# A change to a kernel

A Trainium2 kernel in raw Bass. Each change is traced through the code before it is run; then its result is given, and at the end why.

## The inputs

From the reference program:

~~~python
kernel_name = 'mk_dlrm_tower_d1_rec_r8_28bdd8'
~~~

The reference program's inputs, by name, type and shape:

~~~text
r_dense_t: float32 [512, 256]
ids: int32 [512, 26]
tbl_0: float32 [1250, 64]
tbl_1: float32 [12500, 64]
tbl_2: float32 [12500, 64]
tbl_3: float32 [1250, 64]
tbl_4: float32 [12500, 64]
tbl_5: float32 [1250, 64]
tbl_6: float32 [1250, 64]
tbl_7: float32 [1000, 64]
tbl_8: float32 [1250, 64]
tbl_9: float32 [1250, 64]
tbl_10: float32 [1000, 64]
tbl_11: float32 [1250, 64]
tbl_12: float32 [1250, 64]
tbl_13: float32 [1000, 64]
tbl_14: float32 [1000, 64]
tbl_15: float32 [125000, 64]
tbl_16: float32 [125000, 64]
tbl_17: float32 [1000, 64]
tbl_18: float32 [12500, 64]
tbl_19: float32 [1250, 64]
tbl_20: float32 [1250, 64]
tbl_21: float32 [1000, 64]
tbl_22: float32 [125000, 64]
tbl_23: float32 [12500, 64]
tbl_24: float32 [12500, 64]
tbl_25: float32 [1000, 64]
W_top1: float32 [768, 512]
b_top1: float32 [512]
W_top2: float32 [512, 256]
b_top2: float32 [256]
W_top3: float32 [256, 1]
L0_rec_Wd: float32 [128, 256]
L0_rec_gd: float32 [128]
L0_rec_bd: float32 [128]
L0_rec_Ws: float32 [128, 64]
L0_rec_gs: float32 [128]
L0_rec_bs: float32 [128]
L0_rec_Wsi: float32 [32, 26]
L0_rec_gsi: float32 [32]
L0_rec_bsi: float32 [32]
L0_rec_Wl: float32 [512, 528]
L0_rec_gl: float32 [512]
L0_rec_bl: float32 [512]
~~~

## The kernel

This version passes the check below. Parts that the changes do not touch are left out, as marked.

~~~python
from contextlib import ExitStack
import numpy as np
import concourse.bass as bass
from concourse import mybir
ALU = mybir.AluOpType
ACT = mybir.ActivationFunctionType
AX_X = mybir.AxisListType.X
F32 = mybir.dt.float32
BF16 = mybir.dt.bfloat16
I32 = mybir.dt.int32
P = 128
EPS = 1e-5
B = 512
NF = 26
D = 64
E = 128
PR = 32
DENSE = 256
OUT = 512
KEPT = 384
H1 = 512
H2 = 256
GROUP = 128
NG = B // GROUP
TILES = GROUP * NF // P
PAIRS = TILES // 2
HALF = TILES // 2
QS = 16
QUARTERS = GROUP // QS
BLOCKS = QUARTERS // 2
QUAD = 4 * D
ITEMS = 2 * PR + 3
SLOTS = QS // 4
NB = GROUP // 4
KC = PR // 8
ROW_ONE, ROW_S, ROW_XS = 32, 64, 96
ROWS_X = ROW_XS + 1
def span(k):
    return P * k // NF, (P * k + P - 1) // NF
SPANS = [span(k)[1] - span(k)[0] + 1 for k in range(HALF)]
AT = [sum(SPANS[:k]) for k in range(HALF)]
NSPAN = sum(SPANS)
# ... lines 43 to 50 left out
LAST_PAIR = [(QS * NF * (c + 1) - 1) // P for c in range(BLOCKS)]
FIRST_PAIR = [QS * NF * c // P for c in range(BLOCKS)]
STEPS = NG * PAIRS
QUADS = STEPS // 2
QUADS_AHEAD = 3
TICKS = 4
CHUNKS = [3, 0, 1, 2]
START, END = -24, 150
def pairs_at(tick, lag, n=STEPS):
    k, rest = divmod(tick - lag, TICKS)
    return [k] if rest == 0 and 0 <= k < n else []
def quads_at(tick, lag):
    return [k // 2 for k in pairs_at(tick, lag) if k % 2 == 0]
def blocks_at(tick, lag):
    return [BLOCKS * (k // PAIRS) + c for k in pairs_at(tick, lag) for c in range(BLOCKS) if LAST_PAIR[c] == k % PAIRS]
def groups_at(tick, lag, n=NG):
    return [g for g in range(n) if TICKS * PAIRS * (g + 1) + lag == tick]
def gram_entry(p, k):
    i, c = p % PR, KC * (p // PR) + k
    return None if i == c else (i, c) if i > c else (PR - 1 - i, PR - 1 - c)
STACKING = 16 * 4 * 4
ACT_PARTS = [(1, 1), (1, 2), (1, 3), (3, 2), (3, 3)]
POOL_PARTS = [(2, 0), (2, 1), (2, 2), (2, 3)]
DVE_PARTS = [(a, r) for a in range(4) for r in range(4) if (a, r) not in ACT_PARTS + POOL_PARTS]
EARLY = [slice(0, NB // 2), slice(NB // 2, NB - NB // 4)]
LATE = slice(NB - NB // 4, NB)
LATE_LOADS = 13
NTU, NPC = 2, 2
def wait_if_any(eng, semaphore, value):
    if value > 0:
        eng.wait_ge(semaphore, value)
def dlrm_tower(nc, t):
    ctx = ExitStack()
    with ctx:
        def sb(name, shape, dt=F32):
            return ctx.enter_context(nc.sbuf_tensor(name, shape, dt))
        def pb(name, shape):
            return ctx.enter_context(nc.psum_tensor(name, shape, F32))
        def sem(name):
            return ctx.enter_context(nc.semaphore(name))
# ... lines 91 to 105 left out
        T = sb("T", [P, GROUP // 2, ITEMS])
        gram = sb("gram", [P, 2, ITEMS, NB])
        z = [sb(f"z{i}", [P, 2, 4, KC, NB]) for i in range(2)]
        zm = [sb(f"zm{i}", [P, KC, 4, NB]) for i in range(2)]
        zx = [sb(f"zx{i}", [P, 4, NB]) for i in range(2)]
        f_bn = sb("f_bn", [P, 6])
        f_mv = sb("f_mv", [P, 2])
# ... lines 113 to 181 left out
        TU = [pb(f"tu{i}", [P, 512]) for i in range(NTU)]
        PC = [pb(f"pc{i}", [P, QS, PR]) for i in range(NPC)]
        PY = [pb(f"py{i}", [P, QS, PR]) for i in range(2)]
        PZ = pb("pz", [P, 512])
        PZv = PZ[:, 0:SLOTS * ITEMS].rearrange("p (b c) -> p c b", c=ITEMS)
        PF = pb("pf", [P, 512])
        l_ids = sem("l_ids")
# ... lines 189 to 193 left out
        rows_ready = sem("rows_ready")
        gathered = [sem(f"gathered{pair}") for pair in range(STEPS)]
        consts_ready = sem("consts_ready")
        t_done = sem("t_done")
# ... lines 198 to 203 left out
        f_done = sem("f_done")
        tz_done = sem("tz_done")
        m1_done = sem("m1_done")
        m2_done = sem("m2_done")
        m3_done = sem("m3_done")
        x_done = sem("x_done")
        sc_done = sem("sc_done")
        sc_ready = sem("sc_ready")
        xs_done = sem("xs_done")
        xt_done = sem("xt_done")
        w5_done = sem("w5_done")
        d1_done = sem("d1_done")
        embT_ready = sem("embT_ready")
        wc_ready = sem("wc_ready")
        mbd_ready = sem("mbd_ready")
        u_sd_ready = sem("u_sd_ready")
        cs_ready = sem("cs_ready")
        ysq_ready = sem("ysq_ready")
        y_sd_ready = sem("y_sd_ready")
        xcol_ready = sem("xcol_ready")
        gram_ready = sem("gram_ready")
        f_sd_ready = sem("f_sd_ready")
        zT_ready = sem("zT_ready")
        h1_ready = sem("h1_ready")
        h2_ready = sem("h2_ready")
        y_ready = sem("y_ready")
        x_ms_ready = sem("x_ms_ready")
        xT_ready = sem("xT_ready")
        x_sd_ready = sem("x_sd_ready")
        xs_ready = sem("xs_ready")
        zx_xs_ready = sem("zx_xs_ready")
        wl5_ready = sem("wl5_ready")
        d1_ready = sem("d1_ready")
        dve_setup = sem("dve_setup")
        wsT_ready = sem("wsT_ready")
        wbd_ready = sem("wbd_ready")
        wsi_ready = sem("wsi_ready")
        wd_ready = sem("wd_ready")
        bias_ready = sem("bias_ready")
        x_r_ready = sem("x_r_ready")
        x_rows_ready = sem("x_rows_ready")
        wl_ready = sem("wl_ready")
        fold_ready = sem("fold_ready")
        wg_ready = sem("wg_ready")
        multiplied = sem("multiplied")
        u_sum_ready = sem("u_sum_ready")
        u_ms_ready = sem("u_ms_ready")
        u_r_ready = sem("u_r_ready")
        scaled = sem("scaled")
        y_ms_ready = sem("y_ms_ready")
        y_r_ready = sem("y_r_ready")
        T_ready = sem("T_ready")
        f_bn_ready = sem("f_bn_ready")
        f_mv_ready = sem("f_mv_ready")
        f_r_ready = sem("f_r_ready")
        znorm_ready = sem("znorm_ready")
        h1_sum_ready = sem("h1_sum_ready")
        stacked = [sem(f"stacked{i}") for i in range(2)]
        early_stacked = sem("early_stacked")
        late_stacked = sem("late_stacked")
        zx_late_ready = sem("zx_late_ready")
        wl_summed = sem("wl_summed")
        wl_m_ready = sem("wl_m_ready")
        bl_done = sem("bl_done")
        b1_ready = sem("b1_ready")
        flat_done = sem("flat_done")
        f_sq_ready = sem("f_sq_ready")
        var_done = sem("var_done")
        sd_ready = sem("sd_ready")
        dense_sd_ready = sem("dense_sd_ready")
        f_raw_ready = sem("f_raw_ready")
        w1_ready = sem("w1_ready")
        r_row_ready = sem("r_row_ready")
        linear_ready = sem("linear_ready")
        turned = sem("turned")
        merged = sem("merged")
        stored = sem("stored")
        def last_flat(o):
            return PY[CHUNKS.index(o) % 2][:, :, :].rearrange("p b c -> p (b c)")[:, 0:P]
        variance = PY[0][:, :, :].rearrange("p b c -> p (b c)")[:, 2 * P:3 * P]
        def folded(g, a, r, columns):
            at = PR * (a % 2) + KC * r
            of = gram[PR * a:PR * a + PR, g % 2, at:at + KC, columns]
            row, k, column = of.ap
            return bass.AP(of.tensor, of.offset, [row, (NB * (PR - KC - 2 * KC * r), 2), k, column])
        def layer1(g, m):
            return PF[:, P * m:P * m + P] if g < NG - 1 else [*TU, *(c[:, :, :].rearrange("p b c -> p (b c)") for c in PC)][m][:, 0:P]
        def layer2(g, m):
            return PF[:, P * m:P * m + P] if g < NG - 1 else [PF, PZ][m][:, 0:P]
        def layer3(g):
            return PF[0:1, 0:GROUP] if g < NG - 1 else TU[0][0:1, 0:GROUP]
        block = ctx.enter_context(nc.Block())
        @block.sync
        def _(sp):
            sp.dma_start(index_parts[:, :], t["index_parts"]).then_inc(l_ids, 16)
            sp.dma_start(proj_w[:, :], t["proj_w"]).then_inc(l_proj, 16)
            sp.wait_ge(l_ids, 16)
            sp.dma_start(bias9[:, 0:E], t["bs"].partition_broadcast(P)).then_inc(l_nine, 16)
            sp.dma_start(sel9[:, :, :], t["sel9"]).then_inc(l_nine, 16)
            sp.wait_ge(gathered[5], 32)
            for dst, src in ((wl, "wl"), (wlx, "wlx"), (gb, "gb"), (sel, "sel"), (gbsi, "gbsi"), (mask, "mask"),
                             (glbl, "glbl"), (w1, "w1"), (b1, "b1"), (w2, "w2"), (b2, "b2"), (b2_row, "b2_row"), (w3, "w3")):
                sp.dma_start(dst[tuple(slice(None) for _ in dst.shape)], t[src]).then_inc(l_late, 16)
            def stack(g, samples):
                sp.wait_ge(gram_ready, g * QUARTERS + samples.stop // SLOTS)
                wait_if_any(sp, f_done, g - 1)
                for a in range(4):
                    for r in range(4):
                        sp.dma_start(z[g % 2][PR * r:PR * r + PR, :, a, :, samples], folded(g, a, r, samples)).then_inc(stacked[g % 2], 16)
            for g in range(NG - 1):
                stack(g, slice(0, NB))
            sp.wait_ge(y_ready, NG)
            sp.dma_start(t["out"].rearrange("b one -> one b"), y_row[:, :]).then_inc(stored, 16)
            sp.wait_ge(stored, 16)
        @block.gpsimd
        def _(pool):
            pool.memset(eps[:, :], EPS).then_inc(consts_ready, 1)
            pool.memset(ones[:, :], 1.0).then_inc(consts_ready, 1)
            pool.memset(mbd[:, :], 0.0).then_inc(consts_ready, 1)
            pool.memset(T[:, :, ITEMS - 1:ITEMS], 1.0).then_inc(consts_ready, 1)
            pool.memset(fold[:, :, :], 0.0).then_inc(consts_ready, 1)
            pool.memset(foldx[:, :], 0.0).then_inc(consts_ready, 1)
            for i in range(2):
                pool.memset(zx[i][:, :, :], 0.0).then_inc(consts_ready, 1)
            pool.wait_ge(consts_ready, 8)
            for i in range(2):
                pool.memset(zx[i][ROW_ONE:ROW_ONE + 1, :, :], 1.0).then_inc(consts_ready, 1)
            pool.wait_ge(consts_ready, 10)
            def gather(pairs):
                for pair in pairs:
                    g, j = divmod(pair, PAIRS)
                    if pair % 2 == 0:
                        wait_if_any(pool, t_done, pair // 2 + 1 - QUADS_AHEAD)
                    for half in range(2):
                        pool.indirect_dma_start(
                            emb[:, 2 * pair + half, :], None, t["tables"],
                            bass.IndirectOffsetOnAxis(ap=rows_at[:, 2 * g + half, j:j + 1], axis=0),
                        ).then_inc(gathered[pair], 16)
            pool.wait_ge(rows_ready, 1)
            gather(range(STEPS))
            last = NG - 1
            pool.wait_ge(f_done, last - 1)
            for samples in EARLY:
                pool.wait_ge(gram_ready, last * QUARTERS + samples.stop // SLOTS)
                for a in range(4):
                    for r in range(4):
                        i = pool.tensor_copy(z[last % 2][PR * r:PR * r + PR, :, a, :, samples], folded(last, a, r, samples))
                i.then_inc(early_stacked, 1)
            pool.wait_ge(gram_ready, NG * QUARTERS)
            for a, r in POOL_PARTS:
                i = pool.tensor_copy(z[last % 2][PR * r:PR * r + PR, :, a, :, LATE], folded(last, a, r, LATE))
            i.then_inc(late_stacked, 1)
            for a in (2, 3):
                of = gram[PR * a:PR * a + PR, last % 2, :, :]
                pool.tensor_copy(zx[last % 2][0:PR, a, :], of[:, 2 * PR + a % 2, :])
                i = pool.tensor_copy(zx[last % 2][ROW_S:ROW_S + PR, a, :], of[:, ITEMS - 1, :])
            i.then_inc(zx_late_ready, 1)
        @block.tensor
        def _(pe):
            def transposes(i):
                for half in range(2):
                    pe.wait_ge(gathered[2 * i + half], 32)
                    if half == 0:
                        wait_if_any(pe, multiplied, i + 1 - NTU)
                    if half == 0 and i == 0:
                        pe.wait_ge(l_proj, 16)
                    if half == 0 and i == 1:
                        pe.wait_ge(mbd_ready, 1)
                    mm = pe.transpose(TU[i % NTU][:, P * half:P * half + P],
                                      emb[:, 4 * i + 2 * half:4 * i + 2 * half + 2, :].rearrange("p t d -> p (t d)"), ident)
                mm.then_inc(t_done, 1)
            def spread_products(i):
                pe.wait_ge(embT_ready, i + 1)
                if i == 0:
                    pe.wait_ge(mbd_ready, 1)
                for half in range(2):
                    mm = pe.matmul(TU[i % NTU][:, QUAD + P * half:QUAD + P * half + P],
                                   embT[:, i % 2, P * half:P * half + P], mbd[:, :], start=True, stop=True)
                mm.then_inc(v_done, 1)
            def combine(step):
                g, j = divmod(step, PAIRS)
                pe.wait_ge(scaled, (g * PAIRS + j) // 2 + 1)
                if g == 0:
                    pe.wait_ge(wbd_ready, j + 1)
                of = emb[:, 2 * (g * PAIRS + j):2 * (g * PAIRS + j) + 2, :].rearrange("p t d -> p (t d)")
                for c, col, n, at in pieces(j):
                    m = BLOCKS * g + c
                    first = j == FIRST_PAIR[c]
                    if first:
                        wait_if_any(pe, cs_ready, m + 1 - NPC)
                    mm = pe.matmul(PC[m % NPC][:, :, :].rearrange("p b c -> p (b c)")[:, col:col + n], of,
                                   wbd[:, :, :].rearrange("p b c -> p (b c)")[:, at:at + n],
                                   start=first, stop=col + n == QS * PR, skip_group_check=True)
                    if j == LAST_PAIR[c]:
                        mm.then_inc(c_done, 1)
            def project(m):
                pe.wait_ge(cs_ready, m + 1)
                wait_if_any(pe, T_ready, 2 * m)
                if m == 0:
                    pe.wait_ge(bias_ready, 1)
                    pe.wait_ge(wg_ready, 1)
                for half in range(2):
                    at = slice(D * half, D * half + D)
                    pe.matmul(PY[half][:, :, :].rearrange("p b c -> p (b c)"), bias_l[at, :],
                              bias_r[at, :, :].rearrange("p b c -> p (b c)"),
                              start=True, stop=False, skip_group_check=True)
                for half in range(2):
                    at = slice(D * half, D * half + D)
                    mm = pe.matmul(PY[half][:, :, :].rearrange("p b c -> p (b c)"), wg[at, :],
                                   cs[at, m % 2, :, :].rearrange("p b c -> p (b c)"),
                                   start=False, stop=True, skip_group_check=True)
                mm.then_inc(y_done, 1)
            def gram_products(m, half):
                pe.wait_ge(T_ready, 2 * m + half + 1)
                if m % BLOCKS == 0 and half == 0:
                    pe.wait_ge(xcol_ready, m // BLOCKS + 1)
                wait_if_any(pe, gram_ready, 2 * m + half)
                at = QS // 2 * (2 * (m % BLOCKS) + half)
                for b in range(SLOTS):
                    for h in range(2):
                        of = T[:, at + 2 * b + h, :]
                        mm = pe.matmul(PZ[2 * PR * h:2 * PR * h + 2 * PR, ITEMS * b:ITEMS * (b + 1)],
                                       of[:, 0:2 * PR], of, start=True, stop=True)
                mm.then_inc(z_done, 1)
            def flat_layer(g, k):
                if k == 0:
                    pe.wait_ge(merged, g + 1)
                    pe.wait_ge(zx_xs_ready, g + 1)
                    wait_if_any(pe, y_ready, g)
                    if g == 0:
                        pe.wait_ge(d1_ready, H1 // P)
                        pe.wait_ge(wl5_ready, 1)
                        pe.wait_ge(wl_ready, KC + 1)
                if k < KC:
                    pe.matmul(PF[:, :], zm[g % 2][:, k, :, :].rearrange("p a b -> p (a b)"), wl[:, k, :],
                              start=(k == 0), stop=False)
                else:
                    pe.wait_ge(linear_ready, g + 1)
                    pe.matmul(PF[:, :], zx[g % 2][0:ROWS_X, :, :].rearrange("p a b -> p (a b)"), wl5[0:ROWS_X, :],
                              start=False, stop=True).then_inc(f_done, 1)
            def z_transposes(g):
                pe.wait_ge(znorm_ready, g + 1)
                for c in range(KEPT // P):
                    mm = pe.transpose(PF[:, P * c:P * c + P], znorm[:, P * c:P * c + P], ident)
                mm.then_inc(tz_done, 1)
            def last_flat_layer(n):
                o = CHUNKS[n]
                if n == 0:
                    pe.wait_ge(merged, NG + 1)
                wait_if_any(pe, f_raw_ready, n - 1)
                for k in range(KC):
                    pe.matmul(last_flat(o), wl[:, k, P * o:P * o + P], zm[(NG - 1) % 2][:, k, :, :].rearrange("p a b -> p (a b)"),
                              start=(k == 0), stop=False)
                if n == 0:
                    pe.wait_ge(zx_xs_ready, NG)
                    pe.wait_ge(zx_late_ready, 2)
                pe.matmul(last_flat(o), wl5[0:ROWS_X, P * o:P * o + P], zx[(NG - 1) % 2][0:ROWS_X, :, :].rearrange("p a b -> p (a b)"),
                          start=False, stop=True).then_inc(flat_done, 1)
            def square_sums(n):
                o = CHUNKS[n]
                pe.wait_ge(f_sq_ready, n + 1)
                pe.wait_ge(f_raw_ready, OUT // P - 1)
                mm = pe.matmul(variance, ones[:, :], f_sq[:, o, :], start=(n == 0), stop=(n == OUT // P - 1), skip_group_check=True)
                if n == OUT // P - 1:
                    mm.then_inc(var_done, 1)
            def bias_rows():
                pe.wait_ge(l_late, 16 * LATE_LOADS)
                pe.wait_ge(wl5_ready, 1)
                for m in range(H1 // P):
                    for c in range(KEPT // P):
                        mm = pe.matmul(PF[:, m:m + 1], w1[:, c, P * m:P * m + P], glbl[:, 1, c:c + 1],
                                       start=(c == 0), stop=(c == KEPT // P - 1))
                mm.then_inc(bl_done, 1)
            def dense_layer(m):
                if m == 0:
                    pe.wait_ge(b1_ready, 1)
                wait_if_any(pe, d1_ready, m)
                for c in range(DENSE // P):
                    mm = pe.matmul(PF[:, :], w1[:, 3 + c, P * m:P * m + P], denseT[:, c, :],
                                   start=(c == 0), stop=(c == DENSE // P - 1))
                mm.then_inc(d1_done, 1)
            def mlp1(g, m):
                pe.wait_ge(zT_ready, g + 1)
                if g == 0 and m == 0:
                    pe.wait_ge(w1_ready, KEPT // P)
                for c in range(3):
                    mm = pe.matmul(layer1(g, m), w1[:, c, P * m:P * m + P], zT[:, c, :], start=(c == 0), stop=(c == 2))
                if m == H1 // P - 1:
                    mm.then_inc(m1_done, 1)
            def last_mlp1(c):
                pe.wait_ge(f_raw_ready, CHUNKS.index(c) + 1)
                for m in range(H1 // P):
                    pe.matmul(layer1(NG - 1, m), w1[:, c, P * m:P * m + P], f_raw[:, c, :], start=(c == 0), stop=False)
            def last_dense(m):
                pe.wait_ge(dense_sd_ready, m // 2 + 1)
                pe.matmul(layer1(NG - 1, m), ident, dense_sd[:, m, :], start=False, stop=True).then_inc(m1_done, 1)
            def last_bias2():
                pe.wait_ge(sd_ready, 1)
                pe.wait_ge(y_ready, NG - 1)
                for m in range(H2 // P):
                    pe.matmul(layer2(NG - 1, m), b2_row[0:1, P * m:P * m + P], sd[0:1, :], start=True, stop=False)
            def mlp2(g):
                if g < NG - 1:
                    pe.wait_ge(h1_ready, g + 1)
                    for m in range(H2 // P):
                        for c in range(H1 // P):
                            mm = pe.matmul(layer2(g, m), w2[:, c, P * m:P * m + P], h1[:, c, :],
                                           start=(c == 0), stop=(c == H1 // P - 1))
                else:
                    for c in range(H1 // P):
                        pe.wait_ge(h1_ready, g + c + 1)
# ... lines 515 to 518 left out
            def mlp3(g):
                pe.wait_ge(h2_ready, g + 1)
                for c in range(H2 // P):
                    mm = pe.matmul(layer3(g), w3[:, c:c + 1], h2[:, c, :],
                                   start=(c == 0), stop=(c == H2 // P - 1))
                mm.then_inc(m3_done, 1)
            def bias_sums():
                pe.wait_ge(consts_ready, 2)
                pe.wait_ge(wsi_ready, 1)
                pe.matmul(PZ[:, 0:PR], ones[0:NF, :], wsi_rows[0:NF, 0, :], start=True, stop=True).then_inc(sc_done, 1)
            def spread_matrix():
                pe.wait_ge(l_proj, 16)
                pe.wait_ge(wsT_ready, 1)
                pe.transpose(TU[1][:, 0:P], wsT, ident).then_inc(wc_done, 1)
                pe.wait_ge(wc_ready, 1)
                pe.matmul(TU[1][:, P:2 * P], wc[:, :], wc[:, :], start=True, stop=True).then_inc(m_done, 1)
# ... lines 535 to 542 left out
            def x_transposes():
                pe.wait_ge(x_rows_ready, 1)
                for g in range(NG):
                    mm = pe.transpose(PF[:, GROUP * g:GROUP * (g + 1)], x_rows[:, g, :], ident)
                mm.then_inc(xt_done, 1)
            def x_sums():
                pe.wait_ge(xT_ready, 1)
                pe.matmul(PF[0:1, :], ones[:, 0:1], xT[:, :], start=True, stop=True).then_inc(xs_done, 1)
            def folded_weights():
                pe.wait_ge(fold_ready, 1)
                pe.wait_ge(xs_ready, 1)
                for k in range(KC):
                    pe.matmul(PF[0:ROWS_X, :], fold[:, k, :], wl[:, k, :], start=(k == 0), stop=False)
                pe.matmul(PF[0:ROWS_X, :], foldx[:, :], wlx[:, :], start=False, stop=True).then_inc(w5_done, 1)
            for tick in range(START, END):
                for g in groups_at(tick, 41, NG - 2):
                    flat_layer(g, 1)
                for g in groups_at(tick, 88, NG - 2):
                    mlp3(g)
                for m in blocks_at(tick, 2):
                    project(m)
                for g in groups_at(tick, 48, NG - 2):
                    flat_layer(g, 3)
                for g in groups_at(tick, 57, NG - 2):
                    z_transposes(g)
                for g in groups_at(tick, 48, NG - 2):
                    flat_layer(g, 4)
                for m in pairs_at(tick, 45, H1 // P):
                    dense_layer(m)
                for step in pairs_at(tick, -2):
                    combine(step)
                for g in groups_at(tick, 66, NG - 2):
                    mlp1(g, 1)
                for g in groups_at(tick, 84, NG - 2):
                    mlp2(g)
                if tick == -2:
                    x_transposes()
                for g in groups_at(tick, 68, NG - 2):
                    mlp1(g, 2)
                if tick == -2:
# ... lines 583 to 589 left out
                for m in blocks_at(tick, 12):
                    gram_products(m, 0)
                for g in groups_at(tick, 45, NG - 2):
                    flat_layer(g, 2)
                for g in groups_at(tick, 63, NG - 2):
                    mlp1(g, 0)
                if tick == 20:
                    folded_weights()
                if tick == 35:
                    bias_rows()
                for g in groups_at(tick, 69, NG - 2):
                    mlp1(g, 3)
                for g in groups_at(tick, 40, NG - 2):
                    flat_layer(g, 0)
                for i in quads_at(tick, -20):
# ... lines 605 to 611 left out
            flat_layer(last - 2, 3)
            combine(STEPS - 14)
            flat_layer(last - 2, 4)
            gram_products(end - 5, 0)
# ... lines 616 to 618 left out
            transposes(QUADS - 4)
            combine(STEPS - 13)
            gram_products(end - 5, 1)
            combine(STEPS - 12)
            mlp1(last - 2, 0)
            mlp1(last - 2, 1)
            mlp1(last - 2, 2)
            combine(STEPS - 11)
            mlp1(last - 2, 3)
            gram_products(end - 4, 0)
            spread_products(QUADS - 4)
            transposes(QUADS - 3)
            combine(STEPS - 10)
            gram_products(end - 4, 1)
            spread_products(QUADS - 3)
            combine(STEPS - 9)
            project(end - 3)
            mlp2(last - 2)
            transposes(QUADS - 2)
            combine(STEPS - 8)
            combine(STEPS - 7)
            spread_products(QUADS - 2)
            combine(STEPS - 6)
            combine(STEPS - 5)
            project(end - 2)
            transposes(QUADS - 1)
            gram_products(end - 3, 0)
            combine(STEPS - 4)
            combine(STEPS - 3)
            mlp3(last - 2)
            gram_products(end - 3, 1)
# ... lines 650 to 655 left out
            flat_layer(last - 1, 2)
            combine(STEPS - 2)
            combine(STEPS - 1)
            flat_layer(last - 1, 3)
            flat_layer(last - 1, 4)
# ... lines 661 to 691 left out
        def _(act):
# ... lines 693 to 697 left out
            def spread_matrix():
                act.wait_ge(wc_done, 1)
                act.activation(wc[:, :], TU[1][:, 0:P], ACT.Copy, scale=float(E) ** -0.5).then_inc(wc_ready, 1)
                act.wait_ge(m_done, 1)
                act.wait_ge(consts_ready, 3)
                act.activation(mbd[0:D, 0:D], TU[1][0:D, P:P + D], ACT.Copy)
                act.activation(mbd[D:P, D:P], TU[1][D:P, P + D:2 * P], ACT.Copy).then_inc(mbd_ready, 1)
            def embT_copy(i):
                act.wait_ge(t_done, i + 1)
                act.activation(embT[:, i % 2, :], TU[i % NTU][:, 0:QUAD], ACT.Copy).then_inc(embT_ready, 1)
            def u_spread(i):
                act.wait_ge(u_ms_ready, i + 1)
                act.activation(u_sd[:, i % 2, :], u_ms[:, i % 2, :], ACT.Sqrt).then_inc(u_sd_ready, 1)
            def c_copy(m):
                act.wait_ge(c_done, m + 1)
                wait_if_any(act, y_done, m - 1)
                act.activation(cs[:, m % 2, :, :], PC[m % NPC][:, :, :], ACT.Copy).then_inc(cs_ready, 1)
            def y_square(m):
                act.wait_ge(y_done, m + 1)
                for half in range(2):
                    act.activation(ysq[:, half, :, :], PY[half][:, :, :], ACT.Square,
                                   scale=float(PR) ** -0.5).then_inc(ysq_ready, 1)
            def y_spread(m):
                act.wait_ge(y_ms_ready, 2 * m + 2)
                act.activation(y_sd[:, m % 2, :, :], y_ms[:, m % 2, :, :], ACT.Sqrt, bias=eps[:, :]).then_inc(y_sd_ready, 1)
            def gram_copy(m, half):
                g, q = m // BLOCKS, 2 * (m % BLOCKS) + half
                act.wait_ge(z_done, 2 * m + half + 1)
                wait_if_any(act, stacked[g % 2], STACKING * (g // 2))
                act.activation(gram[:, g % 2, :, SLOTS * q:SLOTS * (q + 1)], PZv,
                               ACT.Copy).then_inc(gram_ready, 1)
            def x_columns(g):
                wait_if_any(act, z_done, g * QUARTERS)
                act.activation(T[:, :, 2 * PR:2 * PR + 2].rearrange("p (b h) s -> p b h s", h=2),
                               xT[:, GROUP * g:GROUP * (g + 1)].rearrange("p (h s b) -> p b h s", h=2, s=2), ACT.Copy).then_inc(xcol_ready, 1)
            def x_sums_copy(g):
                act.wait_ge(consts_ready, 10)
                act.wait_ge(xs_ready, 1)
                wait_if_any(act, f_done, g - 1)
                act.activation(zx[g % 2][ROW_XS:ROW_XS + 1, :, :].rearrange("p a b -> p (a b)"),
                               xs[ROW_XS:ROW_XS + 1, g, :, :].rearrange("p a b -> p (a b)"),
                               ACT.Copy).then_inc(zx_xs_ready, 1)
            def f_spread(g):
                act.wait_ge(f_mv_ready, g + 1)
                act.activation(f_sd[:, :], f_mv[:, 1:2], ACT.Sqrt, bias=eps[:, :]).then_inc(f_sd_ready, 1)
            def z_scaled(g):
                act.wait_ge(l_late, 16 * LATE_LOADS)
                act.wait_ge(tz_done, g + 1)
                for c in range(KEPT // P):
                    a = act.activation(zT[:, c, :], PF[:, P * c:P * c + P], ACT.Copy)
                a.then_inc(zT_ready, 1)
            def scale_w1(c):
                act.wait_ge(bl_done, 1)
                act.activation(w1[:, c, :], w1[:, c, :], ACT.Copy, scale=glbl[:, 0, c:c + 1]).then_inc(w1_ready, 1)
            def last_squares(n):
                act.wait_ge(f_raw_ready, n + 1)
                act.activation(f_sq[:, CHUNKS[n], :], f_raw[:, CHUNKS[n], :], ACT.Square, scale=float(OUT) ** -0.5).then_inc(f_sq_ready, 1)
            def last_sd():
                act.wait_ge(var_done, 1)
                act.activation(sd[:, :], variance, ACT.Sqrt, bias=eps[:, :]).then_inc(sd_ready, 1)
            def late_linear(g):
                for a in range(2):
                    of = gram[PR * a:PR * a + PR, g % 2, :, :]
                    act.activation(zx[g % 2][0:PR, a, :], of[:, 2 * PR + a % 2, :], ACT.Copy)
                    i = act.activation(zx[g % 2][ROW_S:ROW_S + PR, a, :], of[:, ITEMS - 1, :], ACT.Copy)
                i.then_inc(zx_late_ready, 1)
            def dense_copy(m):
                if m == 0:
                    act.wait_ge(b1_ready, 1)
                act.wait_ge(d1_done, m + 1)
                act.activation(dense1[:, m, :], PF[:, :], ACT.Identity, bias=b1_bl[:, m:m + 1]).then_inc(d1_ready, 1)
            def h1_relu(g):
                if g < NG - 1:
                    act.wait_ge(h1_sum_ready, g + 1)
                    act.activation(h1[:, :, :], h1[:, :, :], ACT.Relu).then_inc(h1_ready, 1)
                else:
                    for m in range(H1 // P):
                        act.wait_ge(m1_done, g + m + 1)
                        act.activation(h1[:, m, :], layer1(g, m), ACT.Relu).then_inc(h1_ready, 1)
            def scale_wl(k):
                act.wait_ge(w5_done, 1)
                act.wait_ge(fold_ready, 1)
                act.activation(wl[:, k, :], wl[:, k, :], ACT.Copy, scale=gg[:, 0, k:k + 1], accum_out=wl_sum[:, k:k + 1]).then_inc(wl_summed, 1)
            def centre_wl(k):
                act.wait_ge(wl_m_ready, 1)
                act.activation(wl[:, k, :], wl[:, k, :], ACT.Identity, bias=wl_m[:, k:k + 1]).then_inc(wl_ready, 1)
            def h2_relu(g):
                act.wait_ge(m2_done, g + 1)
                for m in range(H2 // P):
                    if g < NG - 1:
                        a = act.activation(h2[:, m, :], layer2(g, m), ACT.Relu, bias=b2[:, m:m + 1])
                    else:
                        a = act.activation(h2[:, m, :], layer2(g, m), ACT.Relu)
                a.then_inc(h2_ready, 1)
            def y_copy(g):
                act.wait_ge(m3_done, g + 1)
                act.activation(y_row[0:1, GROUP * g:GROUP * (g + 1)], layer3(g),
                               ACT.Copy).then_inc(y_ready, 1)
            def xs_copy():
                act.wait_ge(xs_done, 1)
                act.activation(xs[ROW_XS:ROW_XS + 1, :, :, :].rearrange("p g a b -> p (g a b)"), PF[0:1, :],
                               ACT.Copy).then_inc(xs_ready, 1)
            def wl5_copy():
                act.wait_ge(w5_done, 1)
                act.activation(wl5[0:ROWS_X, :], PF[0:ROWS_X, :], ACT.Copy, accum_out=wl_sum[0:ROWS_X, KC:]).then_inc(wl5_ready, 1)
            def centre_wl5():
                act.wait_ge(wl_m_ready, 2)
                act.activation(wl5[0:ROWS_X, :], wl5[0:ROWS_X, :], ACT.Identity, bias=wl_m[0:ROWS_X, KC:]).then_inc(wl_ready, 1)
            def late_stack(g, samples):
                act.wait_ge(gram_ready, QUARTERS * (g + 1))
                for a, r in ACT_PARTS:
                    i = act.activation(z[g % 2][PR * r:PR * r + PR, :, a, :, samples], folded(g, a, r, samples), ACT.Copy)
                i.then_inc(late_stacked, 1)
# ... lines 811 to 818 left out
            def x_scaled():
                act.wait_ge(l_comb, 16)
                act.wait_ge(xt_done, 1)
                act.activation(xT[:, :], PF[:, :], ACT.Identity, scale=gdbd[:, 0:1],
                               bias=gdbd[:, 1:2]).then_inc(xT_ready, 1)
            for tick in range(START, END):
# ... lines 825 to 828 left out
                if tick == 52:
                    centre_wl5()
                for g in groups_at(tick, -38, NG - 1):
                    x_sums_copy(g)
                if tick == 1:
# ... lines 834 to 841 left out
                for m in blocks_at(tick, 17):
                    gram_copy(m, 1)
                for g in groups_at(tick, 75, NG - 2):
                    h1_relu(g)
                for i in quads_at(tick, -9):
                    u_spread(i)
                if tick == 13:
                    xs_copy()
                for g in groups_at(tick, 84, NG - 2):
                    h2_relu(g)
                if tick == -13:
                    x_spread()
                for g in groups_at(tick, 58, NG - 2):
                    z_scaled(g)
                if tick == -24:
                    spread_matrix()
                for g in groups_at(tick, -33):
                    x_columns(g)
                for m in blocks_at(tick, 4):
                    y_spread(m)
                for m in blocks_at(tick, -4):
                    c_copy(m)
                for g in groups_at(tick, 86, NG - 2):
                    y_copy(g)
                for g in groups_at(tick, 44, NG - 2):
                    f_spread(g)
                for i in quads_at(tick, -22):
# ... lines 869 to 931 left out
        def _(dve):
            steps = [0]
            def chain(ins):
                steps[0] += 1
                ins.then_inc(dve_setup, 1)
                dve.wait_ge(dve_setup, steps[0])
# ... lines 938 to 958 left out
            def x_normalised():
                dve.wait_ge(x_sd_ready, 1)
                dve.reciprocal(x_r[:, :], x_sd[:, :]).then_inc(x_r_ready, 1)
                dve.wait_ge(x_r_ready, 1)
                dve.tensor_tensor(x_rows[:, :, :], PF[:, :].rearrange("p (g e) -> p g e", e=E),
                                  x_r[:, :].unsqueeze(2).to_broadcast([P, NG, E]), ALU.mult).then_inc(x_rows_ready, 1)
            def fold_weights():
# ... lines 966 to 972 left out
                chain(dve.tensor_tensor(fold_b[:, :, :], sel[:, 1, :, :],
                                        gg[:, 2, :].unsqueeze(2).to_broadcast([P, KC, PR]), ALU.mult))
                to = fold[:, :, ROW_S:ROW_S + PR]
                chain(dve.tensor_tensor(to, sel[:, 0, :, :], gg[:, 1, :].unsqueeze(2).to_broadcast([P, KC, PR]), ALU.mult))
                chain(dve.tensor_tensor(to, to, fold_b[:, :, :], ALU.add))
# ... lines 978 to 981 left out
            def first_layer_sums(g):
                dve.wait_ge(m1_done, g + 1)
                dve.wait_ge(d1_ready, H1 // P)
                wait_if_any(dve, m2_done, g)
                dve.tensor_tensor(h1[:, :, :], PF[:, :].rearrange("p (m b) -> p m b", b=GROUP),
                                  dense1[:, :, GROUP * g:GROUP * (g + 1)], ALU.add).then_inc(h1_sum_ready, 1)
            def centre_ws():
                dve.wait_ge(l_proj, 16)
                chain(dve.tensor_reduce(ws_m[:, :], wsT, AX_X, ALU.add))
                chain(dve.tensor_scalar(ws_m[:, :], ws_m[:, :], -1.0 / E, None, ALU.mult))
                dve.tensor_tensor(wsT, wsT, ws_m[:, :].to_broadcast([P, E]), ALU.add).then_inc(wsT_ready, 1)
            def centre_wsi():
                dve.wait_ge(l_comb, 16)
                chain(dve.tensor_reduce(wsi_m[:, :], wsi_rows, AX_X, ALU.add))
                chain(dve.tensor_scalar(wsi_m[:, :], wsi_m[:, :], -1.0 / PR, None, ALU.mult))
                dve.tensor_tensor(wsi_rows, wsi_rows, wsi_m[:, :].unsqueeze(2).to_broadcast([P, HALF, PR]),
                                  ALU.add).then_inc(wsi_ready, 1)
            def centre_wd():
                dve.wait_ge(l_dense, 32)
                chain(dve.tensor_reduce(wd_m[:, :], wdT[:, :, :], AX_X, ALU.add))
                chain(dve.tensor_scalar(wd_m[:, :], wd_m[:, :], -1.0 / E, None, ALU.mult))
                dve.tensor_tensor(wdT[:, :, :], wdT[:, :, :], wd_m[:, :].unsqueeze(2).to_broadcast([P, DENSE // P, E]),
                                  ALU.add).then_inc(wd_ready, 1)
            def gamma_weights():
                dve.wait_ge(wsT_ready, 1)
                dve.wait_ge(l_comb, 16)
                dve.tensor_tensor(wg[:, :], wsT, gs_b, ALU.mult).then_inc(wg_ready, 1)
            def u_sums(i):
                dve.wait_ge(v_done, i + 1)
                dve.tensor_tensor(prod[:, i % 2, :], TU[i % NTU][:, QUAD:2 * QUAD],
                                  emb[:, 4 * i:4 * i + 4, :].rearrange("p t d -> p (t d)"), ALU.mult).then_inc(multiplied, 1)
                dve.wait_ge(multiplied, i + 1)
                dve.tensor_reduce(u_sum[:, i % 2, :], prod[:, i % 2, :].rearrange("p (t d) -> p t d", d=D), AX_X,
                                  ALU.add).then_inc(u_sum_ready, 1)
                dve.wait_ge(u_sum_ready, i + 1)
                dve.tensor_scalar(u_ms[:, i % 2, :], u_sum[:, i % 2, :], 0.0, EPS, ALU.max, ALU.add).then_inc(u_ms_ready, 1)
            def scale_rows(i):
                dve.wait_ge(u_sd_ready, i + 1)
                dve.reciprocal(u_r[:, i % 2, :], u_sd[:, i % 2, :]).then_inc(u_r_ready, 1)
                dve.wait_ge(u_r_ready, i + 1)
                rows = emb[:, 4 * i:4 * i + 4, :]
                dve.tensor_tensor(rows, rows, u_r[:, i % 2, :].unsqueeze(2).to_broadcast([P, 4, D]),
                                  ALU.mult).then_inc(scaled, 1)
            def y_sums(m):
                for half in range(2):
                    dve.wait_ge(ysq_ready, 2 * m + half + 1)
                    dve.tensor_reduce(y_ms[:, m % 2, half, :], ysq[:, half, :, :], AX_X, ALU.add).then_inc(y_ms_ready, 1)
            def normalise(m):
                dve.wait_ge(y_sd_ready, m + 1)
                dve.reciprocal(y_r[:, m % 2, :, :], y_sd[:, m % 2, :, :]).then_inc(y_r_ready, 1)
                dve.wait_ge(y_r_ready, m + 1)
                at = QS * (m % BLOCKS)
                for half in range(2):
                    to = T[:, at + QS // 2 * half:at + QS // 2 * (half + 1), 0:2 * PR].rearrange("p b (s c) -> p b s c", s=2)
                    dve.tensor_tensor(to, PY[half][:, :, :].rearrange("p (b s) c -> p b s c", s=2),
                                      y_r[:, m % 2, half, :].rearrange("p (b s) -> p b s", s=2).unsqueeze(3)
                                      .to_broadcast([P, QS // 2, 2, PR]), ALU.mult).then_inc(T_ready, 1)
# ... lines 1039 to 1045 left out
            def merge(g):
                dve.wait_ge(stacked[g % 2], STACKING * (g // 2 + 1))
                turn_and_choose(g, slice(0, NB), g + 1)
            def early_merge():
                dve.wait_ge(early_stacked, 2)
                turn_and_choose(NG - 1, slice(0, LATE.start), NG)
            def late_merge():
                dve.wait_ge(late_stacked, 3)
                turn_and_choose(NG - 1, LATE, NG + 1)
            def wl_means(n):
                if n == 0:
                    dve.wait_ge(wl_summed, KC)
                    dve.tensor_scalar(wl_m[:, 0:KC], wl_sum[:, 0:KC], -1.0 / OUT, None, ALU.mult).then_inc(wl_m_ready, 1)
                else:
                    dve.wait_ge(wl5_ready, 1)
                    dve.tensor_scalar(wl_m[0:ROWS_X, KC:], wl_sum[0:ROWS_X, KC:], -1.0 / OUT, None, ALU.mult).then_inc(wl_m_ready, 1)
            def bias_of_bl():
                dve.wait_ge(bl_done, 1)
                dve.tensor_tensor(b1_bl[:, :], PF[:, 0:H1 // P], b1[:, :], ALU.add).then_inc(b1_ready, 1)
            def last_chunk(n):
                dve.wait_ge(flat_done, n + 1)
                dve.tensor_copy(f_raw[:, CHUNKS[n], :], last_flat(CHUNKS[n])).then_inc(f_raw_ready, 1)
            def scaled_dense(half):
                if half == 0:
                    dve.wait_ge(sd_ready, 1)
                ms = slice(2 * half, 2 * half + 2)
                dve.tensor_tensor(dense_sd[:, ms, :], dense1[:, ms, GROUP * (NG - 1):],
                                  sd[:, :].unsqueeze(1).to_broadcast([P, 2, GROUP]), ALU.mult).then_inc(dense_sd_ready, 1)
            def last_reciprocal():
                dve.reciprocal(r_row[:, :], sd[0:1, :]).then_inc(r_row_ready, 1)
            def last_y():
                dve.wait_ge(m3_done, NG)
                dve.wait_ge(r_row_ready, 1)
                dve.tensor_tensor(y_row[0:1, GROUP * (NG - 1):], layer3(NG - 1), r_row[:, :], ALU.mult).then_inc(y_ready, 1)
            def late_stack(g, samples):
                dve.wait_ge(gram_ready, QUARTERS * (g + 1))
                for a, r in DVE_PARTS:
                    i = dve.tensor_copy(z[g % 2][PR * r:PR * r + PR, :, a, :, samples], folded(g, a, r, samples))
                i.then_inc(late_stacked, 1)
            def z_stats(g):
                dve.wait_ge(f_done, g + 1)
                dve.bn_stats(f_bn[:, :], PF[:, :]).then_inc(f_bn_ready, 1)
                dve.wait_ge(f_bn_ready, g + 1)
                dve.bn_aggr(f_mv[:, :], f_bn[:, :]).then_inc(f_mv_ready, 1)
            def z_normalised(g):
                dve.wait_ge(f_sd_ready, g + 1)
                dve.reciprocal(f_r[:, :], f_sd[:, :]).then_inc(f_r_ready, 1)
                dve.wait_ge(f_r_ready, g + 1)
                dve.tensor_scalar(znorm[:, :], PF[:, 0:KEPT], f_mv[:, 0:1], f_r[:, :],
                                  ALU.subtract, ALU.mult).then_inc(znorm_ready, 1)
            def linear_features(g, a):
                if a == 0:
                    dve.wait_ge(gram_ready, (g + 1) * QUARTERS)
                    wait_if_any(dve, f_done, g - 1)
                of = gram[PR * a:PR * a + PR, g % 2, :, :]
                dve.tensor_copy(zx[g % 2][0:PR, a, :], of[:, 2 * PR + a % 2, :])
                i = dve.tensor_copy(zx[g % 2][ROW_S:ROW_S + PR, a, :], of[:, ITEMS - 1, :])
                if a == 3:
                    i.then_inc(linear_ready, 1)
            dve.wait_ge(l_ids, 16)
            dve.tensor_tensor(rows_at[:, :, :], ids.rearrange("p (h k) -> p h k", k=HALF),
                              bases.unsqueeze(1).to_broadcast([P, NG * TILES // HALF, HALF]),
                              ALU.add).then_inc(rows_ready, 1)
            for tick in range(START, END):
                for i in quads_at(tick, -15):
                    u_sums(i)
                if tick == -3:
                    bias_parts()
                for m in blocks_at(tick, -1):
                    y_sums(m)
                for k in pairs_at(tick, -18, HALF):
                    place(k)
                for g in groups_at(tick, 68, NG - 2):
                    first_layer_sums(g)
                if tick == -10:
                    x_normalised()
                if tick == -23:
                    centre_ws()
                for g in groups_at(tick, 6, NG - 1):
                    linear_features(g, 0)
                for g in groups_at(tick, 44, NG - 2):
                    z_stats(g)
                if tick == -18:
                    centre_wd()
                for g in groups_at(tick, 32, NG - 1):
                    merge(g)
                if tick == 6:
                    fold_weights()
                if tick == 40:
                    wl_means(0)
                if tick == 48:
                    wl_means(1)
                if tick == 38:
                    bias_of_bl()
                for g in groups_at(tick, 7, NG - 1):
                    linear_features(g, 1)
                for g in groups_at(tick, 44, NG - 2):
                    z_normalised(g)
                for g in groups_at(tick, 9, NG - 1):
                    linear_features(g, 2)
                if tick == -19:
                    centre_wsi()
                for g in groups_at(tick, 10, NG - 1):
                    linear_features(g, 3)
                if tick == -3:
                    gamma_weights()
                for i in quads_at(tick, -12):
                    scale_rows(i)
                for m in blocks_at(tick, 2):
                    normalise(m)
            last = NG - 1
            end = BLOCKS * NG - 1
            u_sums(QUADS - 5)
            y_sums(end - 4)
            normalise(end - 4)
            scale_rows(QUADS - 5)
            first_layer_sums(1)
            u_sums(QUADS - 4)
            u_sums(QUADS - 3)
            linear_features(last - 1, 0)
            scale_rows(QUADS - 4)
            scale_rows(QUADS - 3)
            y_sums(end - 3)
            linear_features(last - 1, 1)
            normalise(end - 3)
            u_sums(QUADS - 2)
            scale_rows(QUADS - 2)
            y_sums(end - 2)
            normalise(end - 2)
            merge(last - 1)
            linear_features(last - 1, 2)
            u_sums(QUADS - 1)
            scale_rows(QUADS - 1)
            y_sums(end - 1)
            linear_features(last - 1, 3)
            normalise(end - 1)
            z_stats(last - 1)
            z_normalised(last - 1)
            y_sums(end)
            normalise(end)
            early_merge()
            late_stack(last, LATE)
            late_merge()
            first_layer_sums(2)
            last_chunk(0)
            last_chunk(1)
            last_chunk(2)
            last_chunk(3)
            scaled_dense(0)
            scaled_dense(1)
            last_reciprocal()
            last_y()
def layouts(inputs):
    f32 = np.float32
    a = {k: np.asarray(v) for k, v in inputs.items()}
    tables = [a[f"tbl_{f}"] for f in range(NF)]
    base = np.cumsum([0] + [x.shape[0] for x in tables[:-1]]).astype(np.int32)
    row = np.arange(HALF * P)
    out = {"tables": np.concatenate(tables, axis=0)}
    half, c, b, s = np.meshgrid(np.arange(2), np.arange(BLOCKS), np.arange(SLOTS), np.arange(4), indexing="ij")
    order = (NB * s + SLOTS * (2 * c + half) + b).reshape(-1)
    ids = a["ids"].reshape(NG, GROUP, NF)[:, order].reshape(NG * TILES, P).T
    out["index_parts"] = np.concatenate([ids, base[row % NF].reshape(HALF, P).T], axis=1)
    wsT = np.concatenate([a["L0_rec_Ws"].T] * 2, axis=0)
    out["proj_w"] = np.concatenate([np.eye(P, dtype=f32), wsT], axis=1)
    in_span = np.zeros((P, NSPAN), f32)
    for k in range(HALF):
        for p in range(P):
            in_span[p, AT[k] + (P * k + p) // NF - span(k)[0]] = 1
    wsi_rows = a["L0_rec_Wsi"].T[(row % NF).reshape(HALF, P).T]
    out["comb_w"] = np.concatenate([wsi_rows.reshape(P, HALF * PR), in_span, np.tile(a["L0_rec_gs"], (P, 1)),
                                    a["L0_rec_gd"][:, None], a["L0_rec_bd"][:, None]], axis=1)
    out["bs"] = a["L0_rec_bs"]
    sel9 = np.zeros((2, D, 3, E + PR), f32)
    for i in range(9):
        sel9[:, i, i // 3, :E] = sel9[:, i, i % 3, E:] = 1
    out["sel9"] = sel9.reshape(P, 3, E + PR)
    out["wdT"] = np.ascontiguousarray(a["L0_rec_Wd"].T.reshape(DENSE // P, P, E).transpose(1, 0, 2))
    out["denseT"] = np.ascontiguousarray(a["r_dense_t"].T.reshape(DENSE // P, P, B).transpose(1, 0, 2))
    wl_in, gsi, bsi = a["L0_rec_Wl"], a["L0_rec_gsi"], a["L0_rec_bsi"]
    wl = np.zeros((P, KC, OUT), f32)
    gb = np.zeros((P, 4, KC), f32)
    sel = np.zeros((P, 2, KC, PR), f32)
    mask = np.zeros((P, KC), np.int32)
    for p in range(P):
        for k in range(KC):
            if gram_entry(p, k):
                i, c = gram_entry(p, k)
                wl[p, k, :] = wl_in[:, (i + 1) * i // 2 + c + 1]
                gb[p, :, k] = gsi[c], gsi[i], bsi[c], bsi[i]
                sel[p, 0, k, c] = sel[p, 1, k, i] = 1
                mask[p, k] = p % PR > KC * (p // PR) + k
    out |= {"wl": wl, "gb": gb, "sel": sel, "mask": mask}
    out["wlx"] = np.stack([wl_in[:, (i + 1) * i // 2] for i in range(PR)], axis=0)
    out["gbsi"] = np.stack([gsi, bsi], axis=1)
    glbl = np.stack([a["L0_rec_gl"][:KEPT], a["L0_rec_bl"][:KEPT]])
# ... lines 1242 to 1250 left out
def kernel(**inputs):
# ... lines 1252 to 1255 left out
    t = {k[:-5]: nc.dram_tensor(k, v.shape, mybir.dt.from_np(v.dtype), kind="ExternalInput").ap()
         for k, v in arrays.items()}
    t["out"] = nc.dram_tensor("y_dram", (B, 1), F32, kind="ExternalOutput").ap()
# ... lines 1259 to 1262 left out
~~~

## The check

Each version is built for the chip and then run in the instruction-level simulator with its race detector on. The run must end, and the outputs must be finite and agree with the reference within bounds. A version can fail by a data race, a semaphore race, a deadlock, NaN or inf, wrong values, a read of memory that it has not written, or a refusal by the build. The simulator fills memory that was never written with NaN and refuses most reads of bytes that still belong to an earlier tile.

## Change 1, to the kernel above

~~~diff
--- before.py
+++ after.py
@@ -262,6 +262,7 @@
         early_stacked = sem("early_stacked")
         late_stacked = sem("late_stacked")
         zx_late_ready = sem("zx_late_ready")
+        zx_pool_ready = sem("zx_pool_ready")
         wl_summed = sem("wl_summed")
         wl_m_ready = sem("wl_m_ready")
         bl_done = sem("bl_done")
@@ -343,6 +344,12 @@
             gather(range(STEPS))
             last = NG - 1
             pool.wait_ge(f_done, last - 1)
+            pool.wait_ge(gram_ready, last * QUARTERS)
+            for a in range(4):
+                of = gram[PR * a:PR * a + PR, (last - 1) % 2, :, :]
+                pool.tensor_copy(zx[(last - 1) % 2][0:PR, a, :], of[:, 2 * PR + a % 2, :])
+                i = pool.tensor_copy(zx[(last - 1) % 2][ROW_S:ROW_S + PR, a, :], of[:, ITEMS - 1, :])
+            i.then_inc(zx_pool_ready, 1)
             for samples in EARLY:
                 pool.wait_ge(gram_ready, last * QUARTERS + samples.stop // SLOTS)
                 for a in range(4):
@@ -438,7 +445,10 @@
                     pe.matmul(PF[:, :], zm[g % 2][:, k, :, :].rearrange("p a b -> p (a b)"), wl[:, k, :],
                               start=(k == 0), stop=False)
                 else:
-                    pe.wait_ge(linear_ready, g + 1)
+                    if g < NG - 2:
+                        pe.wait_ge(linear_ready, g + 1)
+                    else:
+                        pe.wait_ge(zx_pool_ready, 1)
                     pe.matmul(PF[:, :], zx[g % 2][0:ROWS_X, :, :].rearrange("p a b -> p (a b)"), wl5[0:ROWS_X, :],
                               start=False, stop=True).then_inc(f_done, 1)
             def z_transposes(g):
@@ -1121,7 +1131,7 @@
                     x_normalised()
                 if tick == -23:
                     centre_ws()
-                for g in groups_at(tick, 6, NG - 1):
+                for g in groups_at(tick, 6, NG - 2):
                     linear_features(g, 0)
                 for g in groups_at(tick, 44, NG - 2):
                     z_stats(g)
@@ -1137,15 +1147,15 @@
                     wl_means(1)
                 if tick == 38:
                     bias_of_bl()
-                for g in groups_at(tick, 7, NG - 1):
+                for g in groups_at(tick, 7, NG - 2):
                     linear_features(g, 1)
                 for g in groups_at(tick, 44, NG - 2):
                     z_normalised(g)
-                for g in groups_at(tick, 9, NG - 1):
+                for g in groups_at(tick, 9, NG - 2):
                     linear_features(g, 2)
                 if tick == -19:
                     centre_wsi()
-                for g in groups_at(tick, 10, NG - 1):
+                for g in groups_at(tick, 10, NG - 2):
                     linear_features(g, 3)
                 if tick == -3:
                     gamma_weights()
@@ -1162,22 +1172,18 @@
             first_layer_sums(1)
             u_sums(QUADS - 4)
             u_sums(QUADS - 3)
-            linear_features(last - 1, 0)
             scale_rows(QUADS - 4)
             scale_rows(QUADS - 3)
             y_sums(end - 3)
-            linear_features(last - 1, 1)
             normalise(end - 3)
             u_sums(QUADS - 2)
             scale_rows(QUADS - 2)
             y_sums(end - 2)
             normalise(end - 2)
             merge(last - 1)
-            linear_features(last - 1, 2)
             u_sums(QUADS - 1)
             scale_rows(QUADS - 1)
             y_sums(end - 1)
-            linear_features(last - 1, 3)
             normalise(end - 1)
             z_stats(last - 1)
             z_normalised(last - 1)
~~~

### Trace

1. Hunks in order.
 - Hunk 1: new semaphore `zx_pool_ready`.
 - Hunk 2, gpsimd: after `pool.wait_ge(f_done, last - 1)`, a wait on `gram_ready`, then eight `tensor_copy` from `gram[:, 0]` into `zx[0]` rows 0:32 and 64:96, and one increment.
 - Hunk 3, tensor: `flat_layer(g, 4)` waits on `linear_ready` for g < 2, otherwise on `zx_pool_ready` >= 1.
 - Hunks 4 and 5, vector loop: the group limit of `linear_features` goes from NG - 1 to NG - 2.
 - Hunk 6, vector tail: the four calls `linear_features(last - 1, a)` go.

2. Constants: NG = 4, TILES = 26, PAIRS = 13, STEPS = 52, QUADS = 26, QUARTERS = 8, BLOCKS = 4, last = 3. The moved group is 2, with `gram[:, 0]` and `zx[0]`. The semaphore list has 52 `gathered` entries and under a hundred printed names, plus about a dozen hidden lines, so one more stays below the 256 on the core, of which some are reserved.

3. Do the loop limits lose a group? `groups_at(tick, 6, n)` fires at 52(g + 1) + 6: 58, 110, and 162 for g = 2. END is 150, so g = 2 never fired in the loop. Offsets 7, 9 and 10 give 163, 165 and 166 for g = 2 and 111, 113, 114 for g = 1. With NG - 2 = 2, groups 0 and 1 still run, and the loop is unchanged in effect.

4. Does the pool write what the vector engine wrote? The old body: `zx[g % 2][0:PR, a, :]` from `of[:, 2 * PR + a % 2, :]`, and `[ROW_S:ROW_S + PR, a, :]` from `of[:, ITEMS - 1, :]`, with `of = gram[PR * a:PR * a + PR, g % 2, :, :]`. The new body has (last - 1) % 2 = 0 in both places. For a = 0, column 64 from partitions 0..31; a = 1, column 65 from 32..63; a = 3, column 65 from 96..127. Column 66 goes to rows 64..95. All a from 0 to 3 are covered, so the values match.

5. Are the operands legal on GpSimd? `gram` and `zx` are SBUF fp32, with partitions starting at multiples of 32 and 32 of them, and no PSUM is touched. The existing pool tail has the same form for a in (2, 3) with starts 64 and 96. Starts 0 and 32 are aligned likewise.

6. Is `gram[:, 0]` fully written? The pool waits for 24 = 3 * 8. `gram_copy` adds one each time, in order, on ScalarE; the 24th is (m = 11, half = 1), the last slice of group 2. Later copies are group 3 and write `gram[:, 1]`. No group 4 exists, so nothing overwrites the source. Concurrent SP stacking DMAs only read it.

7. Is `zx[0]` free? Its former reader is `flat_layer(0, 4)`, whose matmul gives `f_done` 1. The pool waits for `last - 1` = 2. Former vector writes for group 0 come before that matmul through `linear_ready`. The pool's initial memsets precede through `pool.wait_ge(consts_ready, 10)`. ScalarE writes row 96 in `x_sums_copy(2)`, tick 156 - 38 = 118; the pool touches 0..31 and 64..95 only. Disjoint, so their relative order is irrelevant.

8. Is one increment on the last of eight pool copies enough? The Trainium skill's GPSIMD reference says an instruction completes only when all eight cores have signalled, writes having landed, and each core takes its instructions in FIFO order. The last copy writes rows 64..95, cores 4 and 5, but cores 0 and 1 must still answer for it after their earlier shares. The same page warns that a following Pool instruction may read stale bytes written by another core. Here no copy reads `zx`, and the early stack that follows reads `gram[:, 1]`, written by ScalarE. That warning finds no dependent pair.

9. Does the matmul see everything? `flat_layer(2, 4)` reads `zx[0][0:97]`: rows 0..31 and 64..95 by `zx_pool_ready` 1; row 96 by `zx_xs_ready` 3 in k == 0; rows 32..63 from memsets, which `x_sums_copy` follows through `act.wait_ge(consts_ready, 10)`. `flat_layer` is called with g at most 2 in the printed code, so the else branch is group 2 alone. The new semaphore has one increment and one wait.

10. Cycle through the pool? The pool must first issue all gathers. The last to wait, pair 50, needs `t_done` 25 + 1 - 3 = 23, i.e. `transposes(22)` = `transposes(QUADS - 4)`. PE issues it, and also `transposes(QUADS - 1)`, before `flat_layer(last - 1, 4)`. `f_done` 2 comes from `flat_layer(last - 2, 4)`, earlier still. `gram_ready` 24 needs `gram_products(11, 1)`, printed as `gram_products(end - 4, 1)`, also earlier on PE, plus `gram_copy(11, 1)` in the hidden ScalarE tail. The former vector tail demanded the same 24 before `y_sums(end - 3)`, so ScalarE reached it without waiting for later vector work; dropping that vector demand cannot make it later. The pool's existing wait for 28 comes after the new block and is not needed by `flat_layer(2, 4)`. No cycle appears.

11. Removed waits on the vector engine: `gram_ready` 24 and `f_done` 1. Who leaned on them? `z_stats(1)` at tick 148 already waits for `f_done` 2, so `zm[0]`, written by `merge(2)`, is free of `flat_layer(0)`. `merge(2)` also waits for `stacked[0]` = 512, whose DMAs follow `gram_ready` 24 on SP. The body of `turn_and_choose` is left out.

12. T needs care: `normalise(12)` writes T samples 0..15, which `gram_products(8, ·)` read. Formerly `gram_ready` 24 stood before it. Now the chain is `y_sd_ready` 13, from `y_ms_ready`, from `ysq_ready`, from `y_done` 13. PE issues `project(end - 3)` after `gram_products(end - 4, 1)`, m = 11, and the Trainium skill's TensorE page has matmuls completing in program order. `normalise(13)` to `normalise(15)` depend on later projects, and their rows belonged to m = 9, 10, 11, already behind project 12. The T overwrite remains ordered.

13. Could the vector engine's next `linear_ready` count matter? It now ends at 2, and the printed waits are g + 1 for g = 0, 1 only. Hidden tails are call lists as far as their visible neighbours show; no printed helper waits for 3.

14. Neighbours: the early pool copies write `z[1]`, still behind `f_done` 2. Separate pool instructions write `zx[0]` and `z[1]`. Contention with vector instructions costs time, not order.

15. Weighing: no fault was found. The riskiest new access is the pool's write of `zx[0]` read by `flat_layer(2, 4)`; `pe.wait_ge(zx_pool_ready, 1)` closes its read side and `pool.wait_ge(f_done, last - 1)` its overwrite side. The removed vector wait is next, closed by the `y_done` chain. The forecast is that the version passes, with residual doubt in the hidden tails.

Verdict before the run: it passes the check (chance of passing: 93 in 100).

### Result

The version failed with a data race.

~~~text
RaceCondition: Serialization hazard (Pool instruction with Q7 core 2 reading SBUF partitions 32-47 then Pool instruction with Q7 core 0 reading SBUF partitions 32-47): the earlier instruction completes at semaphore $155 >= 32 and engine Pool has only waited for $155 >= 0 when the current instruction issues; two Q7 cores both reading, or both writing, the same 16 SBUF partitions at the same time can corrupt data and hang the Pool engine (seen on trn2 hardware). Make the Pool engine wait for the earlier instruction's completion before it issues the current one.
Earlier instruction:
I-456 :  PL DMACopy out=[dt.float32@emb_set+6208:[[6656, 128], [1, 64]]] in=[dt.float32@tables_dram_set:[[64, 469500], [1, 64]], dt.int32@rows_at_set+100:[[104, 128], [1, 1]], R[Pool_last_index_454]] queue=qPoolDynamic mode=Copy oob_is_err=True cce_op=AluOpType.bypass single_packet=False ant_dge_precooked=False  update:S[gathered48]+=16
Current instruction:
I-480 :  PL TensorCopy out=[dt.float32@zx0_set+32:[[128, 32], [1, 32]]] in=[dt.float32@gram_set+139296:[[4288, 32], [1, 32]]] 
~~~

## Trying a fix

I-456 is the gather for pair 48, half 1: `emb` offset 6208 = 97 * 64, completing `gathered48` at 32. Its `rows_at` operand spans 128 partitions, so core 2 reads 32-47. I-480 is the new `zx` copy for a = 1: `gram` offset 139296 = 32 * 4288 + 65 * 32. Its operand starts at partition 32, so core 0 reads 32-47. `gram_ready` 24 follows `gram_products(11, 1)`, before which PE has run only `transposes(23)`, covering gathers up to 47. Pairs 48 to 51 stay open. The old first wait, 28, followed `transposes(25)` and covered all; the change put copies ahead of it. Pool needs completion of all four pairs. Direct waits supply it; raising the count toward 28 would tie `flat_layer(2, 4)` to later gram work, whose place rests on left-out lines.

~~~diff
--- before.py
+++ after.py
@@ -346,4 +346,6 @@
             pool.wait_ge(f_done, last - 1)
             pool.wait_ge(gram_ready, last * QUARTERS)
+            for pair in range(STEPS - 4, STEPS):
+                pool.wait_ge(gathered[pair], 32)
             for a in range(4):
                 of = gram[PR * a:PR * a + PR, (last - 1) % 2, :, :]
~~~

Waiting for 32 on `gathered[48]` to `gathered[51]` covers both halves of each open gather before any new copy; `gram_ready` 24 covers pairs up to 47. Each semaphore ends at 32, and the gathers are already issued, so no cycle or count race is added. The Pool copies all have 32-partition operands starting at multiples of 32, so their core assignments agree. Doubt remains about hidden vector and ScalarE tail lines that leaned on the removed vector waits. Chance of passing: 88 in 100.

The patched version passed the check.

The run confirms that waiting for pairs 48 to 51 cures the fault; the patched version was not run on a chip. All of the change stays; the new copies only lose their overlap with those gathers. The early stack comes later on Pool and needs no mend. The rejected count was not tested: `gram_products(end - 3, 0)` and `gram_products(end - 3, 1)`, for 25 and 26, are printed before `flat_layer(last - 1, 4)`; 27 and 28 rest on left-out lines. "Hidden vector" tail is wrong: those calls are printed; the body of `turn_and_choose` is not.

## Why change 1 failed

The rule comes from the message: where different Q7 cores read, or both write, the same 16 SBUF partitions, the Pool engine must wait for the earlier instruction before it issues the later one. Queue order is not enough. Before the change the early stack's wait on `gram_ready` put all the gathers before the first Pool copies of the tail, through the tensor queue's own waits on `gathered`. The hazard is real on trn2, so a chip is exposed to corruption or a hang if the instructions overlap.

The trace in hindsight. No step set the new copies against the gathers issued just before them on the same engine. Step 14, "Neighbours", looked only forward to the early stack. Step 8 treated core overlap only as stale reads and closed with "That warning finds no dependent pair"; two reads were never considered. It also named "cores 4 and 5" for rows 64..95; counted from the start partition, a 32-partition copy uses cores 0 and 1.

Step 10 had the needed facts: pair 50 waits only for `t_done` 23, and the wait for 28 stands after the new block. It dismissed that wait as not needed by `flat_layer(2, 4)`, without asking what it protected for the pool. Steps 11 and 12 asked who leaned on the waits removed from the vector engine; the same question was due for the Pool wait that the new block was placed ahead of. The patched version passed with the vector waits still removed, so no second fault showed.

To carry over. When Pool compute is placed ahead of an existing wait and behind other Pool instructions, indirect DMAs among them, list which of those the remaining waits prove complete. Then compare, core by core from each operand's start partition, the partitions both instructions read as well as those they write.
